# A change to a kernel

A Trainium2 kernel in raw Bass. Each change is traced through the code before it is run; then its result is given, and at the end why.

## The reference

~~~python
import numpy as np
import jax
import jax.numpy as jnp
def _softmax(x, axis=-1):
    return jax.nn.softmax(x, axis=axis)
def _gelu(x):
    return jax.nn.gelu(x, approximate=True)
def _silu(x):
    return jax.nn.silu(x)
def _sigmoid(x):
    return jax.nn.sigmoid(x)
def _layernorm(x, axis=-1, eps=1e-05):
    m = jnp.mean(x, axis=axis, keepdims=True)
    v = jnp.var(x, axis=axis, keepdims=True)
    return (x - m) / jnp.sqrt(v + eps)
def _scatter_add(tgt, idx, src, axis=0):
    return tgt.at[idx].add(src)
def _segment_sum(src, seg, n):
    return jax.ops.segment_sum(src, seg, n)
kernel_name = 'mk_conv_attn_hybrid_d2_conv_nchw256_r2_53d833'
def setup_inputs(seed: int=0):
    np.random.seed(seed)
    _w = jnp.asarray
    def _rec_inputs():
        import jax
        import jax.numpy as jnp
        _gk = jax.random.key(seed)
        x = -0.0002928 + 1 * jax.random.normal(jax.random.fold_in(_gk, 1), (4, 128, 32, 32), jnp.float32)
        return x
    x = _rec_inputs()
    def _L0_conv_setup():
        import jax, jax.numpy as jnp
        import numpy as np
        N, C, H, W = (4, 128, 32, 32)
        C_EMBED = C // 2
        key = jax.random.key(seed)
        k1, k2, k3, k4 = jax.random.split(key, 4)
        x = jax.random.normal(k1, (N, C, H, W), dtype=jnp.float32)
        theta_w = jax.random.normal(k2, (C_EMBED, C), dtype=jnp.float32) * 0.01
        phi_w = jax.random.normal(k3, (C_EMBED, C), dtype=jnp.float32) * 0.01
        proj_w = jax.random.normal(k4, (C, C), dtype=jnp.float32) * 0.01
        return {'x': x, 'theta_w': theta_w, 'phi_w': phi_w, 'proj_w': proj_w}
    _L0_conv_all = _L0_conv_setup()
    _L0_conv_in = {k: v for k, v in _L0_conv_all.items() if k in ('theta_w', 'phi_w', 'proj_w')}
    del _L0_conv_all
    def _L1_attn_setup():
        import jax, jax.numpy as jnp
        import numpy as np
        D = 128
        key = jax.random.key(seed)
        ks = jax.random.split(key, 7)
        B, N = (4, 2048)
        s = 1.0 / np.sqrt(D)
        return {'x': jax.random.normal(ks[0], (B, N, D), dtype=jnp.float32), 'Wk': jax.random.normal(ks[1], (D, D), dtype=jnp.float32) * s, 'bk': jax.random.normal(ks[2], (D,), dtype=jnp.float32) * 0.01, 'Wq': jax.random.normal(ks[3], (D, D), dtype=jnp.float32) * s, 'bq': jax.random.normal(ks[4], (D,), dtype=jnp.float32) * 0.01, 'Wv': jax.random.normal(ks[5], (D, D), dtype=jnp.float32) * s, 'bv': jax.random.normal(ks[6], (D,), dtype=jnp.float32) * 0.01}
    _L1_attn_all = _L1_attn_setup()
    _L1_attn_in = {k: v for k, v in _L1_attn_all.items() if k in ('Wk', 'bk', 'Wq', 'bq', 'Wv', 'bv')}
    del _L1_attn_all
    def _L1_ffn_setup():
        import jax, jax.numpy as jnp
        import numpy as np
        TOP_K = 2
        key = jax.random.key(seed)
        ks = jax.random.split(key, 4)
        B, L, D, H, E = (8, 2048, 128, 512, 8)
        s = 0.02
        return {'x': jax.random.normal(ks[0], (B, L, D), jnp.float32), 'Wg': jax.random.normal(ks[1], (D, E), jnp.float32) * s, 'bg': jnp.zeros((E,), jnp.float32), 'W1': jax.random.normal(ks[2], (E, D, H), jnp.float32) * s, 'b1': jnp.zeros((E, H), jnp.float32), 'W2': jax.random.normal(ks[3], (E, H, D), jnp.float32) * s, 'b2': jnp.zeros((E, D), jnp.float32)}
    _L1_ffn_all = _L1_ffn_setup()
    _L1_ffn_in = {k: v for k, v in _L1_ffn_all.items() if k in ('Wg', 'bg', 'W1', 'b1', 'W2', 'b2')}
    del _L1_ffn_all
    return {'x': x, 'L0_conv_theta_w': _L0_conv_in['theta_w'], 'L0_conv_phi_w': _L0_conv_in['phi_w'], 'L0_conv_proj_w': _L0_conv_in['proj_w'], 'L1_attn_Wk': _L1_attn_in['Wk'], 'L1_attn_bk': _L1_attn_in['bk'], 'L1_attn_Wq': _L1_attn_in['Wq'], 'L1_attn_bq': _L1_attn_in['bq'], 'L1_attn_Wv': _L1_attn_in['Wv'], 'L1_attn_bv': _L1_attn_in['bv'], 'L1_ffn_Wg': _L1_ffn_in['Wg'], 'L1_ffn_bg': _L1_ffn_in['bg'], 'L1_ffn_W1': _L1_ffn_in['W1'], 'L1_ffn_b1': _L1_ffn_in['b1'], 'L1_ffn_W2': _L1_ffn_in['W2'], 'L1_ffn_b2': _L1_ffn_in['b2']}
def reference(x, L0_conv_theta_w, L0_conv_phi_w, L0_conv_proj_w, L1_attn_Wk, L1_attn_bk, L1_attn_Wq, L1_attn_bq, L1_attn_Wv, L1_attn_bv, L1_ffn_Wg, L1_ffn_bg, L1_ffn_W1, L1_ffn_b1, L1_ffn_W2, L1_ffn_b2):
    import jax
    import jax.numpy as jnp
    def _L0_conv_ref(x, theta_w, phi_w, proj_w):
        import jax, jax.numpy as jnp
        import numpy as np
        N, C, H, W = (4, 128, 32, 32)
        C_EMBED = C // 2
        n, c, h, w = x.shape
        s = h * w
        xf = x.reshape(n, c, s)
        theta = jnp.einsum('ec,ncs->nse', theta_w, xf)
        phi = jnp.einsum('ec,ncs->nes', phi_w, xf)
        scale = jnp.sqrt(jnp.float32(theta_w.shape[0]))
        f = jnp.einsum('nse,net->nst', theta, phi) / scale
        f = jax.nn.softmax(f, axis=-1)
        y = jnp.einsum('nst,nct->ncs', f, xf)
        res = jnp.einsum('oc,ncs->nos', proj_w, y)
        return x + res.reshape(n, c, h, w)
    def _L1_attn_ref(x, Wk, bk, Wq, bq, Wv, bv):
        import jax, jax.numpy as jnp
        import numpy as np
        D = 128
        keys = jnp.einsum('bnd,de->bne', x, Wk) + bk
        queries = jnp.einsum('bnd,de->bne', x, Wq) + bq
        values = jnp.einsum('bnd,de->bne', x, Wv) + bv
        scale = 1.0 / jnp.sqrt(jnp.float32(D))
        scores = jnp.einsum('bqd,bkd->bqk', queries, keys) * scale
        attn = jax.nn.softmax(scores, axis=-1)
        out = jnp.einsum('bqk,bkd->bqd', attn, values)
        return out
    def _L1_ffn_ref(x, Wg, bg, W1, b1, W2, b2):
        import jax, jax.numpy as jnp
        import numpy as np
        TOP_K = 2
        B, L, D = x.shape
        E = W1.shape[0]
        xf = x.reshape(-1, D)
        gate_logits = xf @ Wg + bg
        top_w, top_i = jax.lax.top_k(gate_logits, TOP_K)
        top_w = jax.nn.softmax(top_w, axis=-1)
        w_dense = jnp.sum(jax.nn.one_hot(top_i, E, dtype=xf.dtype) * top_w[..., None], axis=1)
        out = jnp.zeros_like(xf)
        for e in range(E):
            h = jax.nn.gelu(xf @ W1[e] + b1[e], approximate=False)
            out = out + w_dense[:, e:e + 1] * (h @ W2[e] + b2[e])
        return out.reshape(B, L, D)
    def _gn(v, G=32, eps=1e-05):
        B_, C_, H_, W_ = v.shape
        g = v.reshape(B_, G, C_ // G, H_, W_)
        m = jnp.mean(g, axis=(2, 3, 4), keepdims=True)
        s = jnp.var(g, axis=(2, 3, 4), keepdims=True)
        return ((g - m) / jnp.sqrt(s + eps)).reshape(v.shape)
    def _ln_c(v, eps=1e-06):
        m = jnp.mean(v, axis=1, keepdims=True)
        s = jnp.var(v, axis=1, keepdims=True)
        return (v - m) / jnp.sqrt(s + eps)
    def _ln_t(v, eps=1e-05):
        m = jnp.mean(v, axis=-1, keepdims=True)
        s = jnp.var(v, axis=-1, keepdims=True)
        return (v - m) / jnp.sqrt(s + eps)
    def _to_tokens(v):
        B_, C_, H_, W_ = v.shape
        return v.reshape(B_, C_, H_ * W_).transpose(0, 2, 1)
    def _from_tokens(t, like):
        B_, C_, H_, W_ = like.shape
        return t.transpose(0, 2, 1).reshape(B_, C_, H_, W_)
    x = _L0_conv_ref(x, L0_conv_theta_w, L0_conv_phi_w, L0_conv_proj_w)
    t = _to_tokens(x)
    t = t + _L1_attn_ref(_ln_t(t), L1_attn_Wk, L1_attn_bk, L1_attn_Wq, L1_attn_bq, L1_attn_Wv, L1_attn_bv)
    t = t + _L1_ffn_ref(_ln_t(t), L1_ffn_Wg, L1_ffn_bg, L1_ffn_W1, L1_ffn_b1, L1_ffn_W2, L1_ffn_b2)
    x = _from_tokens(t, x)
    return x
_drawn_inputs = setup_inputs
def setup_inputs(seed=0):
    import zlib
    import numpy as np
    out = dict(_drawn_inputs(seed))
    spreads = {'L1_ffn_bg': (0.0, 0.1), 'L1_ffn_b1': (0.0, 0.458), 'L1_ffn_b2': (0.0, 0.1)}
    factors = {'L0_conv_theta_w': 8.0,
     'L0_conv_phi_w': 8.0,
     'L0_conv_proj_w': 8.0,
     'L1_attn_bk': 64.0,
     'L1_attn_bq': 34.342,
     'L1_attn_bv': 4.368}
    for name, (base, spread) in spreads.items():
        noise = np.random.default_rng([zlib.crc32(name.encode()), seed]).standard_normal(out[name].shape)
        drawn = base * np.exp(spread * noise) if base else spread * noise
        out[name] = jnp.asarray(drawn.astype(out[name].dtype))
    for name, factor in factors.items():
        out[name] = (out[name] * factor).astype(out[name].dtype)
    return out
~~~

## The kernel

This version passes the check below. Parts that the changes do not touch are left out, as marked.

~~~python
import math
from contextlib import ExitStack
import concourse.bass as bass
from concourse import mybir
F32 = mybir.dt.float32
F16 = mybir.dt.float16
BF16 = mybir.dt.bfloat16
I32 = mybir.dt.int32
U32 = mybir.dt.uint32
ALU = mybir.AluOpType
ACT = mybir.ActivationFunctionType
AX = mybir.AxisListType
P = 128
B = 4
S = 1024
T = S // P
TT = B * T
PAIRS = T // 2
UNITS = 2 * B
# ... lines 20 to 22 left out
WS = 64.0
HALF = 512
VW = P + 1
# ... lines 26 to 28 left out
E = 8
HID = 512
HC = HID // P
TR = 2 * P
CAP = TT * P + TR
CT = CAP // TR
MT = TT * P // TR
FIRST = 8
SECOND = 8
# ... lines 38 to 44 stand in the diff
def build(nc, x, theta_w, phi_w, proj_w, Wk, bk, Wq, bq, Wv, bv, Wg, bg, W1, b1, W2, b2, out):
    ds = bass.ds
    with ExitStack() as ctx:
        def sb(name, shape, dt):
            return ctx.enter_context(nc.sbuf_tensor(name, shape, dt))
# ... lines 50 to 53 left out
        X = sb("X", [P, B, S], F32)
        X16 = sb("X16", [P, 2, S], F16)
        X16h, X16l = (X16[:, j] for j in range(2))
# ... lines 57 to 62 stand in the diff
        VL = sb("VL", [P, 4, T, P], F16)
        EH = sb("EH", [P, 2, T, S], F16)
        EL = sb("EL", [P, 2, T, S], F16)
        E32 = sb("E32", [P, 2, S], F32)
        mx = sb("mx", [P, T], F32)
        mx16 = sb("mx16", [P, 2, PAIRS], F16)
        ident16 = sb("ident16", [P, P], F16)
        ident32 = sb("ident32", [P, P], F32)
        ones16 = sb("ones16", [P, P], F16)
        B2 = sb("B2", [P, P], F16)
# ... lines 73 to 110 left out
        mine = sb("mine", [P, 2, E, T], F32)
        posf = sb("posf", [P, 2, T], F32)
        posi = sb("posi", [P, 2, B * T], U32)
        gap = sb("gap", [P, B, T], F32)
# ... lines 115 to 122 stand in the diff
        E32h = [E32[:, h].rearrange("p (t n) -> p t n", t=2) for h in range(2)]
        tile_ends = sb("tile_ends", [P, MT], F32)
# ... lines 125 to 138 left out
        tabf = sb("tabf", [P, 2, FIRST + SECOND + REST], F32)
# ... lines 140 to 149 left out
        tin = EH0[:, 0:IN_BUFS * 2 * ROW].rearrange("p (b q r) -> p b q r", q=2, r=ROW)
        zT = EH0[:, IN_BUFS * 2 * ROW:IN_BUFS * 2 * ROW + 4 * TR].rearrange("p (b h r) -> p b h r", b=2, h=2)
        hh, hl = (EH1[:, at:at + 2 * HC * TR].rearrange("p (b r) -> p b r", b=2)
                  for at in (4 * TR, 4 * TR + 2 * HC * TR))
        y32 = [t.bitcast(F32)[:, TR * b:TR * (b + 1)].rearrange("p (q c) -> p q c", q=2)
               for t in (EL0, QK0[:, 8 * S:]) for b in range(t.shape[1] // (2 * TR))]
        yid = sb("yid", [P, Y_BUFS, 2], U32)
        VL0 = VL[:].rearrange("p a t c -> p (a t c)")
# ... lines 158 to 164 stand in the diff
        PV = ps("PV", [P, 2, HALF])
        PR = ps("PR", [P, 2, HALF])
        GR = PV[:, 1, 0:3 * P]
        WIDE = [t[:].rearrange("p b n -> p (b n)") for t in (SC, PV)]
# ... lines 169 to 211 left out
        iotas = sem("iotas")
# ... lines 213 to 219 left out
        gap_ready = sem("gap_ready")
        egap_ready = sem("egap_ready")
        rows_ready = sem("rows_ready")
        scattered = [sem(f"scattered{c}") for c in range(B)]
# ... lines 224 to 230 left out
        pad_done = sem("pad_done")
        pad_static = sem("pad_static")
# ... lines 233 to 241 left out
        y_ready = sem("y_ready")
# ... lines 243 to 248 left out
        y_in = [sem(f"y_in{k}") for k in range(2 * B + 2)]
        mixed = sem("mixed")
        summed = sem("summed")
# ... lines 252 to 317 left out
        def _(sp):
# ... lines 319 to 321 left out
            for b in range(B):
                sp.dma_start(X[:, b, :], x[b]).then_inc(x_in[b], 16)
# ... lines 324 to 334 left out
                sp.dma_start(W10b[e // PAIRS][:, e % PAIRS * HID:(e % PAIRS + 1) * HID],
                             W1[e, 0, :].partition_broadcast(P)).then_inc(w1_in, 16)
# ... lines 337 to 344 stand in the diff
                sp.wait_ge(mx_scaled, 2 * m + h + 1)
                for t in range(PAIRS):
                    c = h * HALF + t * P
                    sp.dma_start(QL[0:1, slot(m), c:c + P], mx16[:, h, t:t + 1]).then_inc(row_in[h], 16)
            for m in range(UNITS):
                if m == UNITS - 1:
                    sp.wait_ge(wexp_lo, PAIRS)
                    sp.dma_start(Xw.rearrange("p (e c d) -> p e c d", e=E, c=HC),
                                 W2.rearrange("e (c h) d -> h e c d", c=HC)).then_inc(wexp_in, 16)
# ... lines 354 to 361 left out
                    sp.dma_start(Xw[0:1], b1).then_inc(w1_in, 16)
# ... lines 363 to 376 stand in the diff
                y_rows = ybuf[2 * P * first:2 * P * (first + n), :].rearrange("(t p s) c -> p t s c", p=P, s=2)
                t = first % T
                sp.dma_start(yin[first // T][:, t:t + n], y_rows).then_inc(y_in[k], 16)
            def store(k):
                sp.wait_ge(o_ready, k + 1)
                c = slice(k % 2 * HALF, (k % 2 + 1) * HALF)
                sp.dma_start(out[k // 2][:, c], X[:, k // 2, c]).then_inc(out_done, 16)
            def written(tiles_):
# ... lines 385 to 388 left out
            sp.wait_ge(pad_static, 16 * 2 * E)
            sp.wait_ge(table_ready, 2)
            for c in range(2):
                sp.wait_ge(scattered[c], 16 * 2 * T)
# ... lines 393 to 395 left out
            sp.wait_ge(scattered[2], 16 * 2 * T)
# ... lines 397 to 400 left out
            sp.wait_ge(pad_done, 16 * 2 * E)
            sp.wait_ge(table_ready, 6)
            sp.wait_ge(scattered[3], 16 * 2 * T)
# ... lines 404 to 415 left out
        def _(pool):
# ... lines 417 to 423 left out
            iot(ZN[:, :, 0], [[2 * P, TT]], base=0, channel_multiplier=2).then_inc(iotas, 1)
# ... lines 425 to 430 stand in the diff
            iot(tile_ends[:], [[TR, MT]], base=0, **kw).then_inc(iotas, 1)
            iot(iotaj[:], [[1, REST]], base=0, **kw).then_inc(iotas, 1)
            iot(ecap[:], [[CAP, E]], base=0, **kw).then_inc(iotas, 1)
            iot(ecapt[:], [[CT, E]], base=0, **kw).then_inc(iotas, 1)
# ... lines 435 to 443 stand in the diff
            nc.gpsimd.memset(QK[0:CE, :, 1, :], 0.0).then_inc(preset, 1)
# ... lines 445 to 447 left out
            nc.gpsimd.memset(ZZ[:, :, 0:1], CST).then_inc(preset, 1)
            nc.gpsimd.memset(ZZ[:, :, P:P + 1], 0.0).then_inc(preset, 1)
            nc.gpsimd.memset(pick[:], 0.0).then_inc(pick_zero, 1)
            pool.wait_ge(pick_zero, 1)
            for r in (0, 32):
                k = slice(r, r + E)
# ... lines 454 to 456 left out
            def scatter(first, n):
                for k in range(first, first + n):
# ... lines 459 to 465 stand in the diff
                before = pair_before(s)
                if s >= UNITS or (u is None and a is None and before is None):
                    continue
                def normalise(a_, i):
                    n = i + (PAIRS * a_ + 1)
                    t = ds(i * 2 + T * (a_ % B), 2)
                    k = ds(i * 2, 2)
                    def wide(r, first=0):
# ... lines 474 to 480 left out
                    nc.gpsimd.tensor_tensor(Z[:, :, 1:P], ZC[:, :, 1:P], wide(rstd[:, a_ % 2, k], 1), ALU.mult).then_inc(zh_ready, 1)
# ... lines 482 to 557 left out
        def _(pe):
            def mm(o, w, r, start, stop):
                return nc.tensor.matmul(o, w, r, start=start, stop=stop)
# ... lines 561 to 564 left out
            for s in STEPS:
                u, a, m, v = roles(s)
                n_mx = mx_pairs(s)
                def residual_stream():
                    pe.wait_ge(x_in[v], 16)
                    pe.wait_ge(mx_free, n_mx)
                    for t in range(T):
                        last = nc.tensor.transpose(MX[:, t * P:(t + 1) * P], X[:, v, t * P:(t + 1) * P], ident32[:])
# ... lines 573 to 576 left out
                def transposes(i):
                    bank, _ = product(v, "rows")
                    o_ = rows_product()
                    pe.wait_ge(pr_free[bank], used(v, "rows", i) + 1)
                    pe.wait_ge(z_split, i + (PAIRS * (v - B) + 2))
                    for h in range(2):
                        for q in range(2):
                            t = i * 2 + (T * (v % B) + q)
                            at = h * 256 + q * P
                            last = mm(o_[:, at:at + P], ZZ[:, ds(t, 1), h * P:(h + 1) * P], ident16[:], True, True)
# ... lines 587 to 589 left out
                def values(i):
# ... lines 591 to 595 left out
                    for q in range(2):
                        c = i * 256 + q * P
                        o_ = o[:, q * P:(q + 1) * P]
                        mm(o_, xh[:, ds(c, P)], W16[:, lay, 2, 0, :], True, False)
                        mm(o_, xh[:, ds(c, P)], W16[:, lay, 2, 1, :], False, False)
                        last = mm(o_, xl[:, ds(c, P)], W16[:, lay, 2, 0, :], False, True)
                    last.then_inc(pr_full[bank], 1)
                def projected(name, i):
                    bank, o_ = product(v, name)
# ... lines 605 to 609 left out
                    last = mm(o_, W16[:, lay, j, 1, :], xh[:, ds(i * 256, 256)], False, True)
                    last.then_inc(pr_full[bank], 1)
                def maxima(i, p):
                    pe.wait_ge(mx_free, i * 2 + (n_mx + p + 1))
                    for h in range(2):
                        last = mm(MX[:, h * HALF:(h + 1) * HALF], QH[:, slot(m), ds(i * 256 + p * P, P)],
# ... lines 616 to 648 left out
                def logits(i):
# ... lines 650 to 654 left out
                    for t in range(2 * i, 2 * i + 2):
                        last = router(o_[:, t * E:(t + 1) * E], slice(t * P, (t + 1) * P))
# ... lines 657 to 667 left out
                def rows_whole():
                    for h in range(2):
# ... lines 670 to 673 left out
                        for t in range(h * PAIRS, (h + 1) * PAIRS):
                            if t % 2 == 0:
                                pe.wait_ge(z_split, t // 2 + (PAIRS * (v - B) + 2))
                            for k in range(2):
                                at = k * HALF + t % PAIRS * P
                                last = nc.tensor.transpose(rows_half(h)[:, at:at + P],
                                                           ZZ[:, T * (v % B) + t, k * P:(k + 1) * P], ident16[:])
                        last.then_inc(mx_full, 1)
                def logits_whole():
                    if s > UNITS:
                        full, o_ = last_logits, MX[:, 0:T * E]
                    else:
                        bank, o_ = product(v, "logits")
# ... lines 687 to 689 left out
                    for h in range(2):
                        pe.wait_ge(mx_free, n_mx + h + 2)
                        for t in range(h * PAIRS, (h + 1) * PAIRS):
                            last = router(o_[:, t * E:(t + 1) * E], slice(t * P, (t + 1) * P))
# ... lines 694 to 698 left out
                routed = v is not None and v >= UNITS and not whole(v)
# ... lines 700 to 774 left out
                if s == 0:
                    pe.wait_ge(aug_copied, 1)
                    mm(GR[:, 2 * P:3 * P], WT32[:, 0, :], WT32[:, 1, :], True, True).then_inc(gram_full, 1)
                with pe.Fori(2, PAIRS) as i:
                    pair(i, False, rest=True)
            FT = [PR[:, h, :].bitcast(F16) for h in range(2)]
            def rows_T(j, b, n):
# ... lines 782 to 784 left out
                for h in range(2):
                    for q in range(2):
                        at = h * TR + q * P
                        last = nc.tensor.transpose(FT[b % 2][:, at:at + P], tin[:, b, q, h * P:(h + 1) * P], ident16[:])
                last.then_inc(zt_full, 1)
            def hidden(j, b, first):
# ... lines 791 to 794 left out
                for c in range(HC):
                    o_ = WIDE[b % 2][:, c * TR:(c + 1) * TR]
                    w = ds(e * HID + c * P, P)
                    mm(o_, W1H[:, w], zT[:, b % 2, 0, :], True, False)
                    mm(o_, W1H[:, w], zT[:, b % 2, 1, :], False, False)
                    last = mm(o_, W1L[:, w], zT[:, b % 2, 0, :], False, True)
                last.then_inc(h_full, 1)
            def output(j, b, first, carried_over=False):
                pe.wait_ge(hl_ready, j + 1)
                if not first:
                    pe.wait_ge(y_ready, j - 1)
                e = expert(pe, last_experts if carried_over else tile_expert, b % 2 if carried_over else b)
# ... lines 807 to 822 stand in the diff
            last_experts = expert_registers(pe, "pe_last_expert", 2)
            load_experts(pe, tile_expert, 0)
# ... lines 825 to 872 left out
            for b in range(B):
                if b == 0:
                    pe.wait_ge(y_ready, NT)
                for t in range(T):
                    if b >= 2 and t % PAIRS == 0:
                        pe.wait_ge(o_ready, 2 * b - 3 + t // PAIRS)
                    pe.wait_ge(summed, T * b + t + 1)
                    last = nc.tensor.transpose(WIDE[b % 2][:, t * P:(t + 1) * P], TOK[:, T * b + t, :], ident32[:])
                    if t % PAIRS == PAIRS - 1:
                        last.then_inc(o_full, 1)
        @block.scalar
        def _(act):
# ... lines 885 to 904 left out
            FT = [PR[:, h, 0:TR].bitcast(F16) for h in range(2)]
# ... lines 906 to 908 left out
            for s in STEPS:
                u, a, m, v = roles(s)
                n_mx = mx_pairs(s)
                def high_x():
# ... lines 913 to 916 left out
                    cp(X16h[:], X[:, v, :]).then_inc(x_hi, 1)
                def residual_stream():
                    act.wait_ge(mx_full, n_mx)
                    cp(TOK[:, T * v:T * v + T, :], MX[:]).then_inc(mx_free, 1)
# ... lines 921 to 932 left out
                def values(i):
                    bank, product_ = product(v, "values")
                    act.wait_ge(pr_full[bank], used(v, "values", i) + 1)
                    cp(VH[:, v % 4, ds(i * 2, 2), 0:P], product_, 1 / WS).then_inc(pr_high[bank], 1)
                def projected(name, i):
# ... lines 938 to 940 left out
                    if name == "queries":
                        cp(QH[:, slot(v), c], product_, 1 / WS).then_inc(pr_high[bank], 1)
                    else:
                        cp(KH[0:CE, slot(v), c], product_[0:CE, :], 1 / WS)
                        cp(KL[CE:P, slot(v), c], product_[CE:P, :], 1 / WS).then_inc(pr_high[bank], 1)
                def exponentials(x, i, p, h):
# ... lines 947 to 955 left out
                    nc.scalar.activation(E32h[h][:, p, :], SC[:, p, :], ACT.Exp, scale=sc)
                    nc.scalar.activation(EH[:, x % 2, ds(i * 2 + p, 1), c], SC[:, p, :], ACT.Exp, scale=sc) \
                        .then_inc(sc_free, 1)
                def rstds(a_, i):
                    k = i + (PAIRS * a_ + 1)
                    act.wait_ge(mv_ready, 2 * i + (T * a_ + 2))
                    nc.scalar.activation(lnv[:], mv[:, a_ % 2, ds(i * 2, 2), 1], ACT.Ln, bias=lnc[:, 0:1]) \
                        .then_inc(ln_ready, 1)
# ... lines 964 to 969 stand in the diff
                        exponentials(u, i, 0, 0)
                    if first and v is not None and v < B:
# ... lines 972 to 975 left out
                    if routed and i < 2:
# ... lines 977 to 982 stand in the diff
                        exponentials(*late, 0, 1)
                    if routed and i == 0:
# ... lines 985 to 989 left out
                    if routed and i == 0:
# ... lines 991 to 998 left out
                def normalise(a_, i):
# ... lines 1000 to 1002 left out
                    for q in range(2):
                        k = 2 * i + q
                        t = T * (a_ % B) + k
                        for o_ in ((Z, ZC)[n % 2][:, q, 1:P], ZZ[:, t, 1:P]):
                            last = nc.scalar.activation(o_, TOK[:, t, 1:P], ACT.Identity,
                                                        scale=rstd[:, a_ % 2, k:k + 1], bias=nmr[:, a_ % 2, k:k + 1])
                    last.then_inc(z_ready, 1)
# ... lines 1010 to 1014 left out
                def second_weights(i):
                    act.wait_ge(wexp_in, 16)
                    g = slice(i * T, (i + 1) * T)
                    cp(W2HL[:, g, 0, :], Xg[:, g, :], WS).then_inc(wexp_scaled, 1)
# ... lines 1019 to 1034 left out
                if s == UNITS:
# ... lines 1036 to 1040 left out
                    turned()
                    rstds(a, 0)
# ... lines 1043 to 1048 stand in the diff
                if s == UNITS + 1:
                    rstds(*before)
# ... lines 1051 to 1063 left out
            def gelu(j):
                b = j % 2
                act.wait_ge(h_full, j + 1)
                nc.scalar.activation(WIDE[b], WIDE[b], ACT.Gelu, scale=1 / WS).then_inc(h_ready, 1)
# ... lines 1068 to 1070 left out
                cp(hh[:, b, :], WIDE[b]).then_inc(hh_ready, 1)
            for j in range(NT):
                gelu(j)
                if j + 2 < NT:
# ... lines 1075 to 1081 stand in the diff
                cp(X[:, k // 2, c], WIDE[k // 2 % 2][:, c]).then_inc(o_ready, 1)
        @block.vector
        def _(dve):
            nc.vector.memset(nvec[:], -1.0)
            nc.vector.memset(svec[:, 0:1], 1.0)
            nc.vector.memset(svec[:, 1:2], WS).then_inc(vecs, 1)
            nc.vector.memset(ones16[:], 1.0).then_inc(const_ready, 1)
            nc.vector.memset(B2[:], 0.0).then_inc(b2_zeroed, 1)
# ... lines 1090 to 1092 left out
            nc.vector.memset(svec[0:1, 1:2], WS / CST).then_inc(vecs, 1)
# ... lines 1094 to 1112 left out
            nc.vector.scalar_tensor_tensor(out=W16[:, 0, 2, 1, :], in0=SC[:, 0, P:2 * P], scalar=WS,
                                           in1=W16[:, 0, 2, 0, :], op0=ALU.mult, op1=ALU.subtract).then_inc(w_ready, 1)
            def augment():
# ... lines 1116 to 1120 left out
                nc.vector.scalar_tensor_tensor(out=Wg32[:], in0=Wg0b[:], scalar=nvec[:, 0:1], in1=Wg32[:],
                                               op0=ALU.mult, op1=ALU.add).then_inc(vecs, 1)
# ... lines 1123 to 1126 left out
            def later_weights():
                dve.wait_ge(w_hi, 3)
                for o, i_ in ((W16[:, 1, 0, :, :], GR[:, 2 * P:3 * P]), (W16[:, 1, 2, :, :], W32[:, 4, :])):
                    nc.vector.scalar_tensor_tensor(out=o[:, 1, :], in0=i_, scalar=WS, in1=o[:, 0, :], op0=ALU.mult,
                                                   op1=ALU.subtract).then_inc(w_ready, 1)
                nc.vector.scalar_tensor_tensor(out=WG16[:, 1, :], in0=Wg32[:], scalar=WS, in1=WG16[:, 0, :],
                                               op0=ALU.mult, op1=ALU.subtract).then_inc(w_ready, 1)
                dve.wait_ge(b2_high, 2)
                r = slice(32, 32 + E)
# ... lines 1136 to 1142 stand in the diff
                links += 1
                instruction.then_inc(chain, 1)
                dve.wait_ge(chain, links)
            def tops(c):
# ... lines 1147 to 1149 left out
                link(nc.vector.memset(spare[:], 0.0))
                for t in range(T):
                    nc.vector.max_index(topi[:, t, :], top[:, t, :], lg[:, t, :])
                nc.vector.tensor_tensor(gap[:, c, :], top[:, :, 1], top[:, :, 0], ALU.subtract).then_inc(gap_ready, 1)
                link(nc.vector.memset(spare[:], 0.0))
                link(nc.vector.tensor_copy(topf[:], topi[:, :, 0:2].rearrange("p t s -> p s t")))
            def picks(c):
                nc.vector.tensor_copy(ZN[:, T * c:T * c + T, 1], topf[:, 0, :])
                for q in range(2):
                    last = nc.vector.tensor_tensor(hot[:, q], iota_e[:],
# ... lines 1160 to 1170 stand in the diff
                sums_ = rank_sums(c)
                dve.wait_ge(rank_full, c + 1)
                link(nc.vector.tensor_tensor_scan(flat(befo), sums_[:, E * T - 1:2 * E * T - 1], flat(restart), 0.0,
                                                  ALU.add, ALU.mult))
                link(nc.vector.tensor_tensor(rank_base[:], befo[:], start[:].unsqueeze(2).to_broadcast([P, E, T]),
                                             ALU.add))
                nc.vector.tensor_tensor(flat(rows), sums_[:, 0:E * T], flat(rank_base), ALU.add)
                last = nc.vector.tensor_tensor(start[:], rank_base[:, :, T - 1],
                                               sums_[:, E * T:].rearrange("p (e t) -> p e t", e=E)[:, :, T - 1], ALU.add)
                last.then_inc(rank_read, 1)
                dve.wait_ge(rank_read, c + 1)
                for q in range(2):
                    last = nc.vector.tensor_tensor(mine[:, q], hot[:, q], rows[:], ALU.mult)
                link(last)
                for q in range(2):
                    last = nc.vector.reduce_sum(posf[:, q, :], mine[:, q].rearrange("p e t -> p t e"), AX.X)
# ... lines 1187 to 1194 left out
            def table(at, n, segs):
# ... lines 1196 to 1207 left out
                nc.vector.scalar_tensor_tensor(out=tabi[:, 0, j0], in0=tabf[:, 0, j0], scalar=bases[:, 0:1],
                                               in1=iotaj[:, 0:n], op0=ALU.add, op1=ALU.add).then_inc(table_ready, 1)
# ... lines 1210 to 1228 left out
            for s in STEPS:
# ... lines 1230 to 1281 left out
                def sums(i, p):
# ... lines 1283 to 1296 left out
                def newton_square(a_, i):
                    dve.wait_ge(r0_ready, i + (PAIRS * a_ + 1))
                    nc.vector.tensor_tensor(nt[:], r0[:], r0[:], ALU.mult).then_inc(newton, 1)
                def newton_slope(a_, i):
                    dve.wait_ge(newton, i * 3 + (3 * PAIRS * a_ + 1))
                    nc.vector.scalar_tensor_tensor(out=nt2[:], in0=mv[:, a_ % 2, 2 * i:2 * i + 2, 1], scalar=EPS,
                                                   in1=nt[:], op0=ALU.add, op1=ALU.mult).then_inc(newton, 1)
# ... lines 1304 to 1320 left out
                def logits_whole():
# ... lines 1322 to 1327 left out
                    nc.vector.tensor_scalar(LG[:, v % 2], product_.rearrange("p (t e) -> p t e", e=E), 1 / WS, None,
                                            ALU.mult).then_inc(read, 1)
# ... lines 1330 to 1338 left out
                routed = v is not None and v >= UNITS and not whole(v)
                def pair(i, before):
# ... lines 1341 to 1347 left out
                    if on_a:
                        sums(i, 0)
# ... lines 1350 to 1352 left out
                        residual(i, 0)
                    if u == UNITS - 1 and i > 0:
# ... lines 1355 to 1360 stand in the diff
                    if on_a:
                        written(i, 0)
# ... lines 1363 to 1414 left out
                if s == UNITS:
# ... lines 1416 to 1422 left out
                    logits_whole()
# ... lines 1424 to 1429 stand in the diff
                if s == UNITS + 1:
# ... lines 1431 to 1441 left out
            def low_halves(j):
# ... lines 1443 to 1446 left out
                nc.vector.tensor_tensor(hl[:, b, :], WIDE[b], hh[:, b, :], ALU.subtract).then_inc(hl_ready, 1)
            def output(j):
                b = j % Y_BUFS
                if j >= Y_BUFS:
                    dve.wait_ge(y_out[b], 32 * (j // Y_BUFS))
# ... lines 1452 to 1478 stand in the diff
            logits_whole()
            tops(B - 1)
            picks(B - 1)
            for j in range(NT):
# ... lines 1483 to 1492 left out
                if j == 6:
# ... lines 1494 to 1502 stand in the diff
_SHAPES = {"x": (B, P, S), "L1_attn_bk": (1, P), "L1_attn_bq": (1, P), "L1_attn_bv": (1, P),
# ... lines 1504 to 1519 left out
~~~

## The check

Each version is built for the chip and then run in the instruction-level simulator with its race detector on. The run must end, and the outputs must be finite and agree with the reference within bounds. A version can fail by a data race, a semaphore race, a deadlock, NaN or inf, wrong values, a read of memory that it has not written, or a refusal by the build. The simulator fills memory that was never written with NaN and refuses most reads of bytes that still belong to an earlier tile.

## Change 1, to the kernel above

~~~diff
--- before.py
+++ after.py
@@ -38,7 +38,7 @@
 REST = TT * P * 2 // TR + E - FIRST - SECOND
 NT = TT * P * 2 // TR + E - 1
 EARLY = (B - 1) * S * 2 // TR + E - 1
-ROW = 2 * P + 4
+ROW = 2 * P + 8
 PADS = E + E
 IN_BUFS = 8
 Y_BUFS = 24
@@ -57,6 +57,7 @@
         TOK = sb("TOK", [P, TT, P], F32)
         ZZ = sb("ZZ", [P, TT, ROW], F16)
         ZN = ZZ[:, :, 2 * P:ROW].bitcast(I32)
+        ZW = ZN[:, :, 2:4].bitcast(F32)
         QK = sb("QK", [P, 3, 4, S], F16)
         QH, QL, KH, KL = (QK[:, :, j, :] for j in range(4))
         VH = sb("VH", [P, 4, T, VW], F16)
@@ -115,8 +116,9 @@
         egap = sb("egap", [P, B * T], F32)
         den = sb("den", [P, B * T], F32)
         spare = sb("spare", [P, 1], F32)
-        WT = sb("WT", [P, 2, TT], F32)
-        padid = sb("padid", [P, PADS, 2, 2], I32)
+        WT = sb("WT", [P, 2, T], F32)
+        share = sb("share", [P, 2, 2], F32)
+        padid = sb("padid", [P, PADS, 2, 4], I32)
         zer = sb("zer", [P, 2, 2 * P], F16)
         EH0, EH1 = (EH[:, j].rearrange("p a b -> p (a b)") for j in range(2))
         EL0, EL1 = (EL[:, j].rearrange("p a b -> p (a b)") for j in range(2))
@@ -158,7 +160,7 @@
         half = EL1.shape[1] // 2
         yin = [t.bitcast(F32).rearrange("p (t s c) -> p t s c", t=T, s=2)
                for t in (EL1[:, 0:half], EL1[:, half:], VL0, EH0[:, half:])]
-        zbuf = nc.dram_tensor("zbuf", [E * CAP + E * TR, ROW], F16, kind="Internal").ap()
+        zbuf = nc.dram_tensor("zbuf", [E * CAP + E * TR, ROW // 2], I32, kind="Internal").ap()
         ybuf = nc.dram_tensor("ybuf", [2 * TT * P + PADS * TR, P], F32, kind="Internal").ap()
         SC = ps("SC", [P, 2, HALF])
         MX = ps("MX", [P, S])
@@ -337,8 +339,8 @@
             sp.wait_ge(iotas, 7)
             unused = zbuf[E * CAP:, :].rearrange("(n q p) r -> n p q r", q=2, p=P)
             for n in range(E):
-                sp.dma_start(unused[n, :, :, 0:2 * P], zer[:]).then_inc(pad_static, 16)
-                sp.dma_start(unused[n, :, :, 2 * P:ROW], padid[:, E + n].bitcast(F16)).then_inc(pad_static, 16)
+                sp.dma_start(unused[n, :, :, 0:P], zer[:].bitcast(I32)).then_inc(pad_static, 16)
+                sp.dma_start(unused[n, :, :, P:ROW // 2], padid[:, E + n]).then_inc(pad_static, 16)
             for r in (0, 32):
                 sp.dma_start(B232[r:r + E, :], b2).then_inc(b2_in, 16)
             def row(m, h):
@@ -363,14 +365,14 @@
             def pad(e):
                 r = sp.value_load(padrow[0:1, e:e + 1], min_val=e * CAP, max_val=e * CAP + TT * P)
                 rows_ = zbuf[ds(r, TR), :].rearrange("(q p) r -> p q r", q=2)
-                sp.dma_start(rows_[:, :, 0:2 * P], zer[:]).then_inc(pad_done, 16)
-                sp.dma_start(rows_[:, :, 2 * P:ROW], padid[:, e].bitcast(F16)).then_inc(pad_done, 16)
+                sp.dma_start(rows_[:, :, 0:P], zer[:].bitcast(I32)).then_inc(pad_done, 16)
+                sp.dma_start(rows_[:, :, P:ROW // 2], padid[:, e]).then_inc(pad_done, 16)
             def load_tile(j):
                 b = j % IN_BUFS
                 if j >= IN_BUFS:
                     sp.wait_ge(y_ready, j - IN_BUFS + 1)
                 r = sp.value_load(tabi[0:1, 0, j:j + 1], min_val=0, max_val=(E * CAP + E * TR) // TR - 1)
-                sp.dma_start(tin[:, b], zbuf[ds(r * TR, TR), :].rearrange("(q p) r -> p q r", q=2)) \
+                sp.dma_start(tin[:, b].bitcast(I32), zbuf[ds(r * TR, TR), :].rearrange("(q p) r -> p q r", q=2)) \
                     .then_inc(tin_full[b], 16)
             H = T // 2
             def load_outputs(k, first, n):
@@ -425,6 +427,7 @@
             nc.gpsimd.memset(padid[:, :, :, 1], 2 * E).then_inc(iotas, 1)
             iot(padid[:, :, :, 0], [[TR, PADS], [P, 2]], base=2 * TT * P - 1, channel_multiplier=1) \
                 .then_inc(iotas, 1)
+            nc.gpsimd.memset(padid[:, :, :, 2:4], 0).then_inc(iotas, 1)
             nc.gpsimd.memset(zer[:], 0.0).then_inc(iotas, 1)
             kw = dict(channel_multiplier=0, allow_small_or_imprecise_dtypes=True)
             iot(iota_e[:], [[1, E], [0, T]], base=0, **kw).then_inc(iotas, 1)
@@ -435,9 +438,10 @@
             iot(start[:], [[CAP, E]], base=0, **kw).then_inc(iotas, 1)
             nc.gpsimd.memset(restart[:], 1.0).then_inc(iotas, 1)
             nc.gpsimd.memset(ones16f[:], 1.0).then_inc(iotas, 1)
+            nc.gpsimd.memset(ZW[:, (B - 1) * T:], 1.0).then_inc(iotas, 1)
             nc.gpsimd.memset(tri[:], 1.0).then_inc(tri_zero, 1)
             pool.wait_ge(tri_zero, 1)
-            pool.wait_ge(iotas, 12)
+            pool.wait_ge(iotas, 14)
             nc.gpsimd.affine_select(out=tri[:], in_=tri[:], compare_op=ALU.is_gt, fill=0.0, base=0,
                                     pattern=[[1, P]], channel_multiplier=-1).then_inc(iotas, 1)
             nc.gpsimd.memset(restart[:, :, 0:1], 0.0).then_inc(iotas, 1)
@@ -459,7 +463,7 @@
                     t, q = divmod(k, 2)
                     nc.gpsimd.indirect_dma_start(
                         out=zbuf, out_offset=bass.IndirectOffsetOnAxis(ap=posi[:, q, t:t + 1], axis=0),
-                        in_=ZZ[:, t, :], in_offset=None).then_inc(scattered[t // T], 16)
+                        in_=ZZ[:, t, :].bitcast(I32), in_offset=None).then_inc(scattered[t // T], 16)
             IN_UNIT = 4
             for s in STEPS:
                 u, a, _, _ = roles(s)
@@ -807,16 +811,14 @@
                 both = [W2HL[:, ds(e * HC + c, 1), :, :] for c in range(HC)]
                 mine = pick[:, ds(e, 1), :]
                 for q in range(2):
-                    o_ = MX[:, (b % 2) * HALF + q * TR:(b % 2) * HALF + (q + 1) * TR]
+                    o_ = MX[:, (b % 2) * HALF + q * P:(b % 2) * HALF + (q + 1) * P]
                     for c in range(HC):
                         k = slice(c * TR + q * P, c * TR + (q + 1) * P)
-                        if c < HC - 1:
-                            mm(o_, hh[:, b % 2, k], both[c], c == 0, False)
-                            mm(o_[:, 0:P], hl[:, b % 2, k], both[c][:, :, 0, :], False, False)
-                        else:
-                            mm(o_[:, 0:P], hl[:, b % 2, k], both[c][:, :, 0, :], False, False)
-                            mm(o_[:, 0:P], mine, B2[:], False, False)
-                            last = mm(o_, hh[:, b % 2, k], both[c], False, True)
+                        mm(o_, hh[:, b % 2, k], both[c][:, :, 0, :], c == 0, False)
+                        mm(o_, hl[:, b % 2, k], both[c][:, :, 0, :], False, False)
+                        if c == HC - 1:
+                            mm(o_, mine, B2[:], False, False)
+                        last = mm(o_, hh[:, b % 2, k], both[c][:, :, 1, :], False, c == HC - 1)
                 last.then_inc(y_full, 1)
             pe.wait_ge(table_ready, 2)
             tile_expert = expert_registers(pe, "pe_expert", IN_BUFS)
@@ -964,6 +966,9 @@
                     act.wait_ge(ln_ready, k)
                     nc.scalar.activation(r0[:], lnv[:], ACT.Exp, bias=lnc[:, 1:2], scale=-0.5).then_inc(r0_ready, 1)
                 routed = v is not None and v >= UNITS and not whole(v)
+                def gaps(c):
+                    act.wait_ge(gap_ready, c + 1)
+                    nc.scalar.activation(egap[:, T * c:T * c + T], gap[:, c, :], ACT.Exp).then_inc(egap_ready, 1)
                 def pair(i, before, first=False):
                     late = late_pair(u, a, i)
                     if u is not None:
@@ -977,6 +982,8 @@
                         transposed(3 * i)
                     if u is not None:
                         exponentials(u, i, 1, 0)
+                    if routed and i == 2:
+                        gaps(v - UNITS)
                     if before is not None:
                         rstds(*before)
                     if late is not None:
@@ -1043,6 +1050,7 @@
                     normalise(a, 0)
                     rstds(a, 1)
                     normalise(a, 1)
+                    gaps(2)
                     rstds(a, 2)
                     normalise(a, 2)
                     continue
@@ -1075,7 +1083,7 @@
                     rows_T(j + 2)
             nc.scalar.preload_act_table_set("natural_log_exp_and_others")
             act.wait_ge(gap_ready, B)
-            nc.scalar.activation(egap[:], gap[:].rearrange("p c t -> p (c t)"), ACT.Exp).then_inc(egap_ready, 1)
+            nc.scalar.activation(egap[:, (B - 1) * T:], gap[:, B - 1, :], ACT.Exp).then_inc(egap_ready, 1)
             for k in range(2 * B):
                 act.wait_ge(o_full, k + 1)
                 c = slice(k % 2 * HALF, (k % 2 + 1) * HALF)
@@ -1136,7 +1144,7 @@
                 nc.vector.scalar_tensor_tensor(out=B2[r, :], in0=B232[r, :], scalar=WS, in1=B2[r, :], op0=ALU.mult,
                                                op1=ALU.subtract).then_inc(b2_ready, 1)
             dve.wait_ge(const_ready, 2)
-            dve.wait_ge(iotas, 14)
+            dve.wait_ge(iotas, 16)
             links = 0
             def link(instruction):
                 nonlocal links
@@ -1160,11 +1168,13 @@
                                                    topf[:, q:q + 1, :].to_broadcast([P, E, T]), ALU.is_equal)
                 link(last)
                 nc.vector.tensor_tensor(picked[:], hot[:, 0], hot[:, 1], ALU.add).then_inc(picked_ready, 1)
-            def weigh():
-                dve.wait_ge(egap_ready, 1)
-                link(nc.vector.tensor_scalar(den[:], egap[:], 1.0, WS, ALU.add, ALU.mult))
-                link(nc.vector.reciprocal(WT[:, 0, :], den[:]))
-                link(nc.vector.tensor_tensor(WT[:, 1, :], egap[:], WT[:, 0, :], ALU.mult))
+            def weigh(c):
+                dve.wait_ge(egap_ready, c + 1)
+                t = slice(T * c, T * c + T)
+                first, second = (ZW[:, t, q] if c < B - 1 else WT[:, q, :] for q in range(2))
+                link(nc.vector.tensor_scalar(den[:, t], egap[:, t], 1.0, WS, ALU.add, ALU.mult))
+                link(nc.vector.reciprocal(first, den[:, t]))
+                link(nc.vector.tensor_tensor(second, egap[:, t], first, ALU.mult))
             def place(c):
                 def flat(t):
                     return t[:].rearrange("p e t -> p (e t)")
@@ -1355,6 +1365,7 @@
                         shift(*before)
                         e_low_late(u, i - 1)
                     if routed and i == 2:
+                        weigh(v - UNITS)
                         place(v - UNITS)
                     if on_m:
                         maxima(i, 1)
@@ -1424,6 +1435,7 @@
                     tops(2)
                     picks(2)
                     last_unit_pair(2)
+                    weigh(2)
                     place(2)
                     last_unit_pair(3)
                     continue
@@ -1452,27 +1464,34 @@
                 words = tin[:, j % IN_BUFS, :, 2 * P:ROW].bitcast(I32)
                 nc.vector.scalar_tensor_tensor(out=yid[:, b, :], in0=words[:, :, 1], scalar=tabf[:, 1, j:j + 1],
                                                in1=words[:, :, 0], op0=ALU.not_equal, op1=ALU.add)
+                parts = words[:, :, 2:4].bitcast(F32)
+                link(nc.vector.scalar_tensor_tensor(out=share[:, j % 2, :], in0=words[:, :, 1],
+                                                    scalar=tabf[:, 1, j:j + 1], in1=parts[:, :, 0], op0=ALU.is_equal,
+                                                    op1=ALU.mult))
+                link(nc.vector.tensor_tensor(share[:, j % 2, :], share[:, j % 2, :], parts[:, :, 1], ALU.max))
                 dve.wait_ge(y_full, j + 1)
-                sums = MX[:, (j % 2) * HALF:(j % 2 + 1) * HALF].rearrange("p (q k d) -> p q d k", q=2, k=2)
-                nc.vector.reduce_sum(y32[b], sums, AX.X).then_inc(y_ready, 1)
-            def mix(n):
-                t, half = divmod(n, 2)
-                if half == 0:
-                    if t < (B - 1) * T and t % PAIRS == 0:
-                        dve.wait_ge(y_in[t // PAIRS], 16)
-                    if t >= (B - 1) * T and t % 2 == 0:
-                        dve.wait_ge(y_in[2 * (B - 1) + t % T // 2], 16)
-                    src, w = yin[t // T][:, t % T, 0, :], WT[:, 0, t:t + 1]
-                else:
-                    src, w = yin[t // T][:, t % T, 1, :], WT[:, 1, t:t + 1]
-                    dve.wait_ge(mixed, t + 1)
-                nc.vector.scalar_tensor_tensor(out=TOK[:, t, :], in0=src, scalar=w, in1=TOK[:, t, :], op0=ALU.mult,
-                                               op1=ALU.add).then_inc(summed if half else mixed, 1)
-            def mixes(ns):
-                tiles_ = sorted(set(n // 2 for n in ns))
+                for q in range(2):
+                    at = (j % 2) * HALF + q * P
+                    last = nc.vector.tensor_scalar(y32[b][:, q, :], MX[:, at:at + P], share[:, j % 2, q:q + 1], None,
+                                                   ALU.mult)
+                last.then_inc(y_ready, 1)
+            def add_halves(k):
+                t = slice(k * PAIRS, (k + 1) * PAIRS)
+                at = slice(k % 2 * PAIRS, (k % 2 + 1) * PAIRS)
+                dve.wait_ge(y_in[k], 16)
+                link(nc.vector.tensor_tensor(TOK[:, t, :], TOK[:, t, :], yin[k // 2][:, at, 0, :], ALU.add))
+                link(nc.vector.tensor_tensor(TOK[:, t, :], TOK[:, t, :], yin[k // 2][:, at, 1, :], ALU.add))
+                nc.vector.memset(spare[:], 0.0).then_inc(summed, PAIRS)
+            def mix(k):
+                dve.wait_ge(y_in[2 * (B - 1) + k], 16)
                 for half in range(2):
-                    for t in tiles_:
-                        mix(2 * t + half)
+                    for i in (2 * k, 2 * k + 1):
+                        t = (B - 1) * T + i
+                        if half:
+                            dve.wait_ge(mixed, i + 1)
+                        nc.vector.scalar_tensor_tensor(out=TOK[:, t, :], in0=yin[B - 1][:, i, half, :],
+                                                       scalar=WT[:, half, i:i + 1], in1=TOK[:, t, :], op0=ALU.mult,
+                                                       op1=ALU.add).then_inc(summed if half else mixed, 1)
             second_weights(1)
             counted_tiles(takes[:], ALU.is_ge, TR)
             counted_tiles(touched[:], ALU.is_gt, 0)
@@ -1494,9 +1513,11 @@
                     table(FIRST + SECOND, REST, 2 * E)
             for j in (NT - 2, NT - 1):
                 output(j)
-            weigh()
-            for k in range(T * B // 2):
-                mixes(range(4 * k, 4 * k + 4))
+            for k in range(2 * (B - 1)):
+                add_halves(k)
+            weigh(B - 1)
+            for k in range(T // 2):
+                mix(k)
 _INS = ["x", "L0_conv_theta_w", "L0_conv_phi_w", "L0_conv_proj_w", "L1_attn_Wk", "L1_attn_bk", "L1_attn_Wq",
         "L1_attn_bq", "L1_attn_Wv", "L1_attn_bv", "L1_ffn_Wg", "L1_ffn_bg", "L1_ffn_W1", "L1_ffn_b1", "L1_ffn_W2",
         "L1_ffn_b2"]
~~~

### Trace

1. The diff, in order.
- `ROW` goes from 260 to 264 fp16. `ZW` is an fp32 view of int words 2:4 of each `ZZ` tail.
- `WT` shrinks to [P,2,8], `share` [P,2,2] is new, and `padid` gets four words.
- `zbuf` becomes int32 with 132 columns. The pad, load and scatter DMAs get int32 views.
- Pool gains a memset of `padid[..., 2:4]` and one of `ZW` for chunk 3. The `iotas` waits go 12 to 14 and 14 to 16.
- PE `output` accumulates into 128 columns per q instead of 256.
- ACT gets `gaps(c)`, and the last Exp covers chunk 3 only.
- DVE gets `weigh(c)`, the `share` lines, `tensor_scalar` evacuation, `add_halves` and a new `mix(k)`.

2. Sizes. A `ZZ` row is 528 bytes, so the tail at fp16 column 256 (byte 512) and word 2 at byte 520 are 4-byte aligned. `ZZ` grows by 256 bytes and `padid` by 256, while `WT` loses 192 and `share` adds 16. Net growth is 336 bytes per partition, too small to sum against an unprinted total.

3. Does the longer row break the overlay in `EH0`? `tin` now spans 0..4224 and `zT` 4224..5248, where they were 0..4160 and 4160..5184. `yin[3]` starts at 4096 with 512 columns per t. Both before and after, the overlapped t are 0, 1 and 2, so the same two `load_outputs` pieces collide with them. Buffer 7 is last used by j=31 of NT=39, and its `words` reads precede that tile's `y_ready`. The exact waits before loading chunk 3 are left out, but the set of colliding loads is unchanged.

4. `iotas` counts. Pool issues: ZN 1, padid memset 2, padid iota 3, new padid memset 4, zer 5, iota_e 6, tile_ends 7, iotaj 8, ecap 9, ecapt 10, start 11, restart 12, ones16f 13, ZW 14. `pool.wait_ge(iotas, 14)` covers all of them. The affine select gives 15 and the restart edge 16, matching `dve.wait_ge(iotas, 16)`. SP still waits for 7: does that still cover its sources? `zer` is now fifth and the last `padid` write fourth, so yes. A further reader of `iotas` in an unprinted line cannot be examined.

5. DMA shapes. `unused[n, :, :, 0:P]` is [128,2,128] int32 against `zer.bitcast(I32)` [128,2,128]; the tail is [128,2,4] against `padid[:, E + n]` [128,2,4]. `tin[:, b].bitcast(I32)` is [128,2,132], which matches the zbuf rows. The scatter sends [128,132] with row index `posi`, and the row step follows the new shape. Source and destination types agree, so no cast is involved.

6. Who writes `ZW` before the scatter? For c=0..2, `weigh(c)` runs on DVE immediately or shortly before `place(c)`, and each of its three instructions passes through `link`, which waits for `chain`. The positions come from `place`, so a scatter that needs them comes after the weights have landed. For chunk 3 the Pool memset is awaited at count 14, and Pool issues the scatter later. Every word of every scattered row is written; pad rows carry zeros from `padid`.

7. Meaning of `share`. Take a real row whose first expert is the tile's: `is_equal` gives 1, times the first weight, then max with the second. The gap is second minus first, hence at most 0, so egap ≤ 1 and the first weight is the larger: the result is the first. If the tile is the second expert: max(0, second) = second. Chunk 3 holds 1.0 in both words, so share is 1 and `WT` is applied later in `mix`. A pad row gives 0. The 1/WS factor sits in `den` in each case, applied exactly once.

8. PE output. Per q the old code put hh·W2hi + hl·W2hi + bias in columns 0:P and hh·W2lo in P:2P, then reduced. The new code accumulates the same four products into `MX[b%2*512 + q*128]`. Does q=1's `start` damage q=0, which shares the bank? The Trainium skill's PSUM page says first_mm clears bits over the bank, not data; q=0's group has ended by then, so its sum stands. DVE reads `(j % 2) * HALF + q * P`, the same columns. PE waits `y_ready, j - 1` before reusing a bank, and `y_ready` is now raised by the second `tensor_scalar`, after both reads. PE and DVE are therefore in different banks.

9. `share` hazards on DVE. Both writers pass through `link`, so the scalar operand is not read stale; the skill's VectorE page warns of exactly that case. Slot j%2 is rewritten two tiles later, after intervening chain waits. `tensor_scalar` takes one PSUM tensor and an SBUF [P,1] scalar, which is legal. The new `parts` reads come before this tile's `y_ready`, so `load_tile(j + 8)` cannot overwrite them.

10. The gap/egap loop between ACT and DVE. `egap_ready` rises once each for c=0,1 (routed, i==2), c=2 (s==UNITS) and c=3 at the end: 1,2,3,4, matching `c + 1`. Can it lock? `gaps(c)` waits for `tops(c)`, and `place(c)` already consumes `picks(c)`, which reads topf from `tops`; so that part precedes `weigh` on DVE. At s==UNITS ACT reaches `gaps(2)` after `normalise(a, 1)`; DVE has issued `last_unit_pair(2)` before `weigh(2)`, which should include what pair 1 needs. For c=0,1 ACT first runs `exponentials(u, 2, 1, 0)`; DVE issues `e_low_late(u, i - 1)` before `weigh`, but the PE waits feeding that exponential are partly left out. No printed line makes them depend on work after `weigh`.

11. The tail. `add_halves(k)` for k=0..5 waits `y_in[k]`, adds four tiles twice under `link`, then a memset of `spare` raises `summed` by 4. After k=0 it is 4, after k=5 it is 24. PE waits T*b+t+1, so b=0,t=0 passes at 4 with tiles 0..3 finished; t=4 needs 5, met at 8. `mix(0)` raises `mixed` to 2, then the second half waits 1 and 2 and raises `summed` to 25 and 26. `mix(3)` ends at 32. `y_in[6..9]` exist among ten.

12. Is a compute increment of 4 legal? The Trainium skill's overview lists compute semaphores as incremented by 1. The language only says they can increment by 1, and the same `then_inc` carries a value argument. No printed check refuses 4, so this remains a modest doubt.

13. Weighing. The arithmetic, views, counts and orders close. Remaining risks are the new cross-engine wait in `weigh(c)` amid unprinted lines and the increment of 4. The riskiest new access is the scatter's read of `ZW`, closed by the linked `weigh(c)` ahead of `place(c)`. The forecast is a pass.

Verdict before the run: it passes the check (chance of passing: 80 in 100).

### Result

The version passed the check. It also gave the right result on a Trainium2 chip.

## Why change 1 passed

A near version produced NaN or inf:

~~~text
NonfiniteError: ZZ has 7 nan elements, 0.02071496212121212%
~~~

From that version to this one:

~~~diff
--- before.py
+++ after.py
@@ -161,5 +161,5 @@
         yin = [t.bitcast(F32).rearrange("p (t s c) -> p t s c", t=T, s=2)
                for t in (EL1[:, 0:half], EL1[:, half:], VL0, EH0[:, half:])]
-        zbuf = nc.dram_tensor("zbuf", [E * CAP + E * TR, ROW], F16, kind="Internal").ap()
+        zbuf = nc.dram_tensor("zbuf", [E * CAP + E * TR, ROW // 2], I32, kind="Internal").ap()
         ybuf = nc.dram_tensor("ybuf", [2 * TT * P + PADS * TR, P], F32, kind="Internal").ap()
         SC = ps("SC", [P, 2, HALF])
@@ -340,6 +340,6 @@
             unused = zbuf[E * CAP:, :].rearrange("(n q p) r -> n p q r", q=2, p=P)
             for n in range(E):
-                sp.dma_start(unused[n, :, :, 0:2 * P], zer[:]).then_inc(pad_static, 16)
-                sp.dma_start(unused[n, :, :, 2 * P:ROW], padid[:, E + n].bitcast(F16)).then_inc(pad_static, 16)
+                sp.dma_start(unused[n, :, :, 0:P], zer[:].bitcast(I32)).then_inc(pad_static, 16)
+                sp.dma_start(unused[n, :, :, P:ROW // 2], padid[:, E + n]).then_inc(pad_static, 16)
             for r in (0, 32):
                 sp.dma_start(B232[r:r + E, :], b2).then_inc(b2_in, 16)
@@ -366,6 +366,6 @@
                 r = sp.value_load(padrow[0:1, e:e + 1], min_val=e * CAP, max_val=e * CAP + TT * P)
                 rows_ = zbuf[ds(r, TR), :].rearrange("(q p) r -> p q r", q=2)
-                sp.dma_start(rows_[:, :, 0:2 * P], zer[:]).then_inc(pad_done, 16)
-                sp.dma_start(rows_[:, :, 2 * P:ROW], padid[:, e].bitcast(F16)).then_inc(pad_done, 16)
+                sp.dma_start(rows_[:, :, 0:P], zer[:].bitcast(I32)).then_inc(pad_done, 16)
+                sp.dma_start(rows_[:, :, P:ROW // 2], padid[:, e]).then_inc(pad_done, 16)
             def load_tile(j):
                 b = j % IN_BUFS
@@ -373,5 +373,5 @@
                     sp.wait_ge(y_ready, j - IN_BUFS + 1)
                 r = sp.value_load(tabi[0:1, 0, j:j + 1], min_val=0, max_val=(E * CAP + E * TR) // TR - 1)
-                sp.dma_start(tin[:, b], zbuf[ds(r * TR, TR), :].rearrange("(q p) r -> p q r", q=2)) \
+                sp.dma_start(tin[:, b].bitcast(I32), zbuf[ds(r * TR, TR), :].rearrange("(q p) r -> p q r", q=2)) \
                     .then_inc(tin_full[b], 16)
             H = T // 2
@@ -464,5 +464,5 @@
                     nc.gpsimd.indirect_dma_start(
                         out=zbuf, out_offset=bass.IndirectOffsetOnAxis(ap=posi[:, q, t:t + 1], axis=0),
-                        in_=ZZ[:, t, :], in_offset=None).then_inc(scattered[t // T], 16)
+                        in_=ZZ[:, t, :].bitcast(I32), in_offset=None).then_inc(scattered[t // T], 16)
             IN_UNIT = 4
             for s in STEPS:
~~~

The sharpest point is what type the scatter gives the row tail. `ZW` puts fp32 weights into words 2:4 of each `ZZ` tail. Read as fp16, each weight becomes two elements; its low half is arbitrary mantissa bits, and one pattern in 32 has an all-ones exponent, which is NaN or inf.

The near version sent `in_=ZZ[:, t, :]` as fp16, and the message reports 7 NaN elements in `ZZ`. 7 / 0.0207149621% is 33792 = 128 × 264, exactly one `ZZ[:, t, :]`. Its 128 × 2 weights give 256 low halves, so about 8 bad patterns are expected. The instruction is not named, but among the lines that differ only the indirect scatter reads `ZZ`, and its slice has exactly this size.

The message does not state the rule, but with the repair it shows one: the simulator rejects NaN in the source of this copy, judged by the dtype of the view through which it is read. Here `.bitcast(I32)` on the scatter's source, `zbuf` declared `I32`, and `tin[:, b].bitcast(I32)` on the way back keep every copy integer.

The older kernel could send fp16 because its tail held only token ids and expert numbers: ids stay at 12286 or less, below 0x7C00 = 31744, and upper halves are zero. Chunk 3's 1.0 is harmless too, since its halves are 0x3F80 and 0. The near version was not run on a chip, where a same-type copy should only move bytes.

The trace in hindsight. The forecast was right, but the deciding risk was never tested. One sentence of step 10 is too broad: `e_low_late(u, i - 1)` stands under `if u == UNITS - 1 and i > 0:`, so DVE issues it before `weigh` only in the step of the last unit, not for both c=0 and c=1. Step 5 saw the int32 views and checked only shapes and whether a cast is involved; step 6 asked who writes `ZW`, and step 13 rightly chose the scatter's read of it, yet closed it by order alone. None asked what the fp32 bits look like as fp16. The pass settles step 12's doubt: an increment of 4 in `then_inc(summed, PAIRS)` is accepted by build, simulator and chip, although the Trainium skill's overview says compute semaphores increment by 1. It also settles step 10's open wait between `gaps` and `weigh`, which rested on left-out lines, and step 4's unseen readers of `iotas`.

To carry over. When fp32 words are packed into a row that is copied under a 16-bit float type, check whether their halves can form NaN patterns in that type, and whether every copy of the row reads it through an integer view.
